# A change to a kernel

A Trainium2 kernel in raw Bass. Each change is traced through the code before it is run; then its result is given, and at the end why.

## The inputs

From the reference program:

~~~python
kernel_name = 'mk_cond_seq_d2_seqx_r2_78c132'
~~~

The reference program's inputs, by name, type and shape:

~~~text
x: float32 [4, 1024, 512]
cond_1024: float32 [4, 512]
L0_cond_ada_w: float32 [512, 3072]
L0_cond_ada_b: float32 [3072]
L0_cond_ssm_w1: float32 [512, 512]
L0_cond_ssm_b1: float32 [512]
L0_cond_ssm_w2: float32 [512, 512]
L0_cond_ssm_b2: float32 [512]
L0_cond_ff_w1: float32 [512, 1024]
L0_cond_ff_b1: float32 [1024]
L0_cond_ff_w2: float32 [1024, 512]
L0_cond_ff_b2: float32 [512]
L1_cond_ln_g: float32 [512]
L1_cond_ln_b: float32 [512]
L1_cond_Wg: float32 [512, 512]
L1_cond_bg: float32 [512]
L1_cond_Wb: float32 [512, 512]
L1_cond_bb: float32 [512]
L1_cond_Wqkv: float32 [1536, 512]
L1_cond_bqkv: float32 [1536]
L1_cond_Wp: float32 [512, 512]
L1_cond_bp: float32 [512]
L1_cond_W1: float32 [2048, 512]
L1_cond_b1: float32 [2048]
L1_cond_W2: float32 [512, 2048]
L1_cond_b2: float32 [512]
~~~

## The kernel

This version passes the check below. Parts that the changes do not touch are left out, as marked.

~~~python
from contextlib import ExitStack
import concourse.bass as bass
from concourse import mybir
P = 128
B, N, D = 4, 1024, 512
T = B * N
FF = 2 * D
H, HD = 16, 32
KT = D // P
FT = FF // P
CH = 512
NCH = T // CH
TT = CH // P
G = B * KT
# ... lines 15 to 20 stand in the diff
ALU = mybir.AluOpType
ACT = mybir.ActivationFunctionType
AX = mybir.AxisListType
SHIFT_MSA, SCALE_MSA, GATE_MSA, SHIFT_MLP, SCALE_MLP, GATE_MLP, GAMMA, BETA, SLN_S, SLN_T = range(10)
TURNED = (SCALE_MSA, SHIFT_MSA, SCALE_MLP, SHIFT_MLP, SLN_S, SLN_T)
SPREAD = (GATE_MSA, GATE_MLP, SLN_S, SLN_T)
# ... lines 27 to 29 left out
HI, LO = 0, 1
TERMS = ((HI, HI), (HI, LO), (LO, HI))
# ... lines 32 to 34 left out
def add_bias(pe, sh, out, row):
    at = BIAS_AT[row // 2]
    pe.matmul(out, sh.ones2[at:at + 2, :], sh.bias_rows[at:at + 2, row % 2, :], start=True, stop=False)
def split_product(pe, out, stationary, moving, start, stop):
    for n, (a, b) in enumerate(TERMS):
        last = pe.matmul(out, stationary(a), moving(b), start=start and n == 0, stop=stop and n == len(TERMS) - 1)
    return last
def wait_apart(eng, passed, waits):
# ... lines 43 to 48 stand in the diff
    with ExitStack() as ctx:
        def sb(name, shape, dt=F32):
            return ctx.enter_context(nc.sbuf_tensor(name, shape, dt))
        def sem(name):
            return ctx.enter_context(nc.semaphore(name))
        RING = 4
        mod_w = sb("mod_w", [P, RING, KT, D])
        cond = sb("cond", [P, KT, B])
        silu = sb("silu", [P, KT, B])
        rows = sb("rows", [B, 10, D])
        lngb4 = sb("lngb4", [B, 2, D])
        br_raw = sb("br_raw", [BIAS_AT[1] + 2, 2, D])
# ... lines 61 to 63 left out
        mv = sb("su_mv", [P, TT, 2])
        ve = sb("su_ve", [P, TT])
        rstd = sb("su_rstd", [P, TT])
        cond_loaded = sem("su_cond_loaded")
        consts_loaded = sem("su_consts_loaded")
        x_loaded = sem("su_x_loaded")
# ... lines 70 to 72 left out
        mod_w_loaded = [sem(f"su_mod_w_loaded{i}") for i in range(RING)]
# ... lines 74 to 89 left out
        def _(sp):
            for n in range(8):
                if n >= RING:
                    sp.wait_ge(row_ps_ready, n - RING + 1)
                src = ada_w[:, n * D:(n + 1) * D] if n < 6 else (wg_t if n == 6 else wb_t)
# ... lines 95 to 98 left out
        def _(act):
# ... lines 100 to 116 left out
        def _(pe):
            pe.wait_ge(silu_ready, 1)
            for n in range(8):
                pe.wait_ge(mod_w_loaded[n % RING], 16 * (n // RING + 1))
# ... lines 121 to 133 left out
        def _(dve):
# ... lines 135 to 137 left out
            for n, at in enumerate(BIAS_AT):
                pair = slice(at, at + 2)
                nc.vector.tensor_copy(br_hi[pair], br_raw[pair]).then_inc(br_step, 1)
                dve.wait_ge(br_step, n + 1)
                nc.vector.scalar_tensor_tensor(sh.bias_rows[pair], br_hi[pair].bitcast(F32), mask2[pair, 0:1], br_raw[pair], ALU.mult, ALU.add)
            dve.wait_ge(x_loaded, 16)
            for t in range(TT):
                nc.vector.bn_stats(stats[:, t, :], sh.xa[:, t, :]).then_inc(stats_ready, 1)
            for t in range(TT):
                dve.wait_ge(stats_ready, t + 1)
# ... lines 148 to 154 stand in the diff
                    w = (n - 3) // 2
                    dve.wait_ge(w_hi, w + 1)
                    split_in_place(nc.vector, sh, w).then_inc(w_lo, 1)
                dve.wait_ge(row_ps_ready, n + 1)
# ... lines 159 to 161 left out
            nc.vector.tensor_tensor(rows[:, SLN_S, :], rows[:, GAMMA, :], lngb4[:, 0, :], ALU.mult).then_inc(gb_step, 1)
            nc.vector.tensor_tensor(rows[:, SLN_T, :], rows[:, GAMMA, :], lngb4[:, 1, :], ALU.mult).then_inc(gb_step, 1)
# ... lines 164 to 168 left out
        def _(pool):
# ... lines 170 to 174 left out
            nc.gpsimd.tensor_tensor(ve[:], mv[:, :, 1], sh.eps[:, 0], ALU.add).then_inc(ve_ready, 1)
            pool.wait_ge(ve_ready, 2)
            nc.gpsimd.tensor_tensor(rstd[:], ve[:], sh.minus_half[:], ALU.pow).then_inc(rstd_ready, 1)
            pool.wait_ge(gb_step, 3)
            for i, row in enumerate(SPREAD):
                pool.dma_start(sh.rows_d[i], rows[:, row, :]).then_inc(rows_stored, 16)
# ... lines 181 to 184 left out
def l0_stage(nc, sh, x_in, wqkv):
    with ExitStack() as ctx:
        def sb(name, shape, dt=F32):
            return ctx.enter_context(nc.sbuf_tensor(name, shape, dt))
        def sem(name):
# ... lines 190 to 197 stand in the diff
        gate = sb("l0_gate", [P, 2, D])
        stats = sb("l0_stats", [P, 2, TT, 6])
        mv = sb("l0_mv", [P, 2, TT, 2])
        ve = sb("l0_ve", [P, 2, TT])
        rstd = sb("l0_rstd", [P, 2, TT])
        x_loaded = sem("l0_x_loaded")
        gate_loaded = [sem("l0_gate_msa_loaded"), sem("l0_gate_mlp_loaded")]
        xn_ready = [sem("l0_xn1_ready"), sem("l0_xn2_ready")]
        turned = [sem("l0_t1_done"), sem("l0_t2_done")]
# ... lines 207 to 210 left out
        l1_done = sem("l0_l1_done")
# ... lines 212 to 220 left out
        qkv_loaded = [sem(f"l0_qkv{c}_loaded") for c in range(3)]
# ... lines 222 to 242 left out
        block = ctx.enter_context(nc.Block())
        @block.sync
        def _(sp):
            def load_x(s):
                sp.dma_start(x[:], x_v[s]).then_inc(x_loaded, 16)
# ... lines 248 to 255 stand in the diff
                    if parity == 1:
                        load_gate(0, b_next)
                if not first:
                    store(s - 1, 1 - parity)
                    if parity == 0 and not last:
                        load_gate(1, b_next)
            def store(s, slot):
                sp.wait_ge(x2_ready, TT * (s + 1))
                sp.dma_start(x2_v[s], x1[:, slot]).then_inc(x1_free, 16)
            def load_qkv(c):
                dst = sh.w0_raw[:, LO, c, :].rearrange("p (k n) -> p k n", k=KT)
                sp.dma_start(dst, wqkv[c].rearrange("(k p) n -> p k n", p=P)).then_inc(qkv_loaded[c], 16)
# ... lines 268 to 285 left out
        def _(pe):
# ... lines 287 to 363 left out
        def _(act):
# ... lines 365 to 401 left out
        def _(dve):
            def hi_parts(u0, n, dst):
                for i in range(n):
                    dve.wait_ge(gt_full, u0 + i + 1)
                    nc.vector.tensor_copy(dst[:, HI, i, :], gt[:, i % 2, :]).then_inc(gt_hi, 1)
            def ln_stats(which, s, src):
                s = s - (1 - which)
                for t in range(TT):
                    nc.vector.bn_stats(stats[:, which, t, :], src[:, t, :]).then_inc(stats_ready[which], 1)
                for t in range(TT):
                    wait_apart(dve, sh.dve_passed, [(stats_ready[which], TT * s + t + 1)])
                    nc.vector.bn_aggr(mv[:, which, t, :], stats[:, which, t, :]).then_inc(mv_ready[which], 1)
            def ln_apply(which, s, src):
                dve.wait_ge(rstd_ready[which], s + which)
                for t in range(TT):
                    if which == 1 and not (isinstance(s, int) and s == 0):
                        dve.wait_ge(turned[which], TT * (s - 1) + t + 1)
                    nc.vector.tensor_scalar(xn[which][:, t, :], src[:, t, :], mv[:, which, t, 0:1], rstd[:, which, t:t + 1],
                                            ALU.subtract, ALU.mult).then_inc(xn_ready[which], 1)
            def residual(which, s, half, src, dst, done, ready):
                for t in range(TT):
                    dve.wait_ge(done, TT * s + t + 1)
                    nc.vector.tensor_tensor(half[t][:], half[t][:], gate[:, which, :], ALU.mult).then_inc(gated[which], 1)
                    dve.wait_ge(gated[which], TT * s + t + 1)
                    nc.vector.tensor_tensor(dst[:, t, :], half[t][:], src[:, t, :], ALU.add).then_inc(ready, 1)
# ... lines 427 to 429 left out
            def step(s, parity, b, b_prev, first, last):
                lo, hi = banks(parity, 0), banks(parity, 1)
                hi_parts(uses(s, U_L1), KT, ht)
                if first:
                    for n in range(2, 4):
# ... lines 435 to 451 stand in the diff
                if not last:
                    hi_parts(uses(s, U_T1), KT, nt)
                hi_parts(uses(s, U_F1 - (KT if last else 0)), FT, hf)
            nc.vector.memset(ve[:], 0.0).then_inc(x1_free, 32)
            hi_parts(uses(None, U_T1), KT, nt)
# ... lines 457 to 466 left out
        def _(pool):
# ... lines 468 to 472 left out
            def inv_std(which, s):
                s = s - (1 - which)
                pool.wait_ge(mv_ready[which], TT * (s + 1))
                nc.gpsimd.tensor_tensor(ve[:, which, :], mv[:, which, :, 1], sh.eps[:, 0], ALU.add).then_inc(ve_ready[which], 1)
                pool.wait_ge(ve_ready[which], s + 1)
                nc.gpsimd.tensor_tensor(rstd[:, which, :], ve[:, which, :], sh.minus_half[:], ALU.pow).then_inc(rstd_ready[which], 1)
# ... lines 479 to 497 left out
def qkv_stage(nc, sh):
    with ExitStack() as ctx:
        def sb(name, shape, dt=F32):
            return ctx.enter_context(nc.sbuf_tensor(name, shape, dt))
        def sem(name):
            return ctx.enter_context(nc.semaphore(name))
        NM = 2 * KT
        w = sh.w0[:, :, 0:3].rearrange("p a c (k n) -> p a c k n", k=KT)
        x = [sh.xa, sb("qk_x", [P, TT, D])]
        xn = sb("qk_xn", [P, TT, D])
        nt = sb("qk_nt", [P, 2, 2, KT, CH], F32R)
# ... lines 509 to 512 left out
        mv = sb("qk_mv", [P, TT, 2])
        ve = sb("qk_ve", [P, TT])
        rstd = sb("qk_rstd", [P, TT])
        x_loaded = [sem("qk_x_loaded0"), sem("qk_x_loaded1")]
# ... lines 517 to 519 left out
        turned = sem("qk_turned")
# ... lines 521 to 523 left out
        qk_free = sem("qk_qk_free")
# ... lines 525 to 530 left out
        def _(sp):
            def load_x(s, slot):
                sp.dma_start(x[slot][:], x_v[s]).then_inc(x_loaded[slot], 16)
            def step(b, half):
                s = 2 * b + half
                for m in range(NM):
                    sp.wait_ge(qk_lo, NM * s + m + 1)
                    dst = sh.qk_d[m // KT, :, KT * b + m % KT, :, half * CH:(half + 1) * CH]
                    sp.dma_start(dst.rearrange("h p n -> p h n"), qk[:, m].bitcast(F32)).then_inc(qk_free, 16)
            load_x(1, 1)
            with sp.Fori(0, B - 1) as b:
                for half in range(2):
# ... lines 543 to 551 stand in the diff
                if lo is not None:
                    pe.wait_ge(qk_lo, lo)
                for t in range(TT):
                    pe.wait_ge(xn_ready, TT * s + t + 1)
                    for k in range(KT):
                        last = pe.transpose(ps[k][:, t * P:(t + 1) * P], xn[:, t, k * P:(k + 1) * P], sh.ident[:])
                    last.then_inc(turned, 1)
            def step(s, parity, last):
                pe.wait_ge(gt_hi, KT * (s + 1))
                pe.wait_ge(gt_lo, KT * (s + 1))
                for m in range(NM):
# ... lines 563 to 570 left out
                for t in range(TT):
                    pe.wait_ge(qk_lo, NM * s + KT + t + 1)
# ... lines 573 to 585 left out
        def _(act):
# ... lines 587 to 620 left out
        def _(dve):
# ... lines 622 to 658 left out
        def _(pool):
            def inv_std(s):
                pool.wait_ge(mv_ready, TT * (s + 1))
                nc.gpsimd.tensor_tensor(ve[:], mv[:, :, 1], sh.eps[:, 1], ALU.add).then_inc(ve_ready, 1)
                pool.wait_ge(ve_ready, s + 1)
                nc.gpsimd.tensor_tensor(rstd[:], ve[:], sh.minus_half[:], ALU.pow).then_inc(rstd_ready, 1)
            def lo_parts(s, parity):
                for k in range(KT):
                    pool.wait_ge(gt_hi, KT * s + k + 1)
                    nc.gpsimd.tensor_tensor(nt[:, parity, LO, k, :], gt[:, k % 2, :],
                                            nt[:, parity, HI, k, :].bitcast(F32), ALU.subtract).then_inc(gt_lo, 1)
# ... lines 670 to 677 left out
                lo_parts(2 * b + 1, 1)
def attention_stage(nc, sh, wp_t):
    with ExitStack() as ctx:
        def sb(name, shape, dt=F32):
# ... lines 682 to 688 stand in the diff
        LEAD = 13
        SWITCH = STEPS - LEAD
# ... lines 691 to 696 stand in the diff
        probs = sb("at_probs", [P, 4, HG, CH])
        psum2 = sb("at_pair", [P, 2, HG, CH])
        av_sb = sb("at_av_sb", [P, QH, CH])
        den_sb = sb("at_den_sb", [P, QH, CH])
        rden = sb("at_rden", [P, QH, CH])
        out = sb("at_out", [P, QH, CH])
        mrow = sb("at_mrow", [P, QH, UNITS])
# ... lines 704 to 710 stand in the diff
        e_done, max_done = sem("at_e_done"), sem("at_max_done")
        neg_ready = sem("at_neg_ready")
        negt_done, negt_taken = sem("at_negt_done"), sem("at_negt_taken")
        av_done, av_taken = sem("at_av_done"), sem("at_av_taken")
        pair_ready = sem("at_pair_ready")
        den_done, den_taken = sem("at_den_done"), sem("at_den_taken")
        rden_ready = sem("at_rden_ready")
        out_ready = sem("at_out_ready")
        wp_loaded, wp_split = sem("at_wp_loaded"), sem("at_wp_split")
        out_free = [sem("at_out_free0"), sem("at_out_free1")]
        et = sh.ps[0:2]
# ... lines 722 to 738 stand in the diff
            whose, at = (g + 1, (slot + 1) % RING) if i >= SWITCH else (g, slot)
            n = 2 * ((i - SWITCH) % STEPS)
            return [(whose, at, (n + a) // UNITS, (n + a) % UNITS, QH * UNITS * whose + n + a) for a in range(2)]
        FIRST_UNITS = 2 * LEAD
# ... lines 743 to 756 stand in the diff
                for part in range(2):
                    dst = qs[96 + part:97 + part, slot, half].bitcast(F32).rearrange("o j (c q) -> o (j c) q", q=P)
                    sp.dma_start(dst, neg_t[part * UNITS:(part + 1) * UNITS, :]).then_inc(negm_loaded, 16)
            def store(g, half):
# ... lines 761 to 769 stand in the diff
                if with_next:
# ... lines 771 to 784 stand in the diff
                g, slot, half, u, n = unit
                j, c = u // TT, u % TT
                if keys == 0 and not (isinstance(n, int) and n < 2):
                    pe.wait_ge(max_done, n - 1)
                pe.matmul(e_ps[u % 2][:, keys, :], qs[0:96, slot, half, j, c * P:(c + 1) * P],
                          ks[0:96, slot, j, keys * CH:(keys + 1) * CH], start=True, stop=True).then_inc(e_done, 1)
            def turn_neg(g, half):
                pe.wait_ge(neg_ready, 2 * halves(g, half))
                if not (isinstance(g, int) and g == 0):
                    pe.wait_ge(den_taken, halves(g, half) - 2)
                pe.transpose(den_ps[0:2 * UNITS, 0:P], neg[:].rearrange("p a n -> p (a n)"), sh.ident[:]).then_inc(negt_done, 1)
            def energies(g, slot, i, j):
                if not (isinstance(g, int) and HG * (STEPS * g + i) + j < 2):
                    pe.wait_ge(exp_done, HG * (STEPS * g + i) + j - 1)
                pe.matmul(et[j % 2][:], ks[0:98, slot, j, (i % KC) * P:(i % KC + 1) * P],
                          qs[0:98, slot, i // KC, j, :], start=True, stop=True).then_inc(et_done, 1)
            def av(g, slot, i):
                kc = i % KC
                pe.wait_ge(exp_done, HG * (STEPS * g + i + 1))
                if kc == 0 and not (isinstance(g, int) and g == 0 and i == 0):
                    pe.wait_ge(av_taken, QH * g + i // KC)
                for j in range(HG):
                    rows = slice(HD * j, HD * (j + 1))
                    last = pe.matmul(av_ps[rows, :], v[:, slot, kc, rows], probs[:, kc % 4, j, :],
                                     start=kc == 0, stop=kc == KC - 1)
                last.then_inc(av_done, 1)
            def den(g, pair, turned=None):
                pe.wait_ge(pair_ready, PAIRS * g + pair + 1)
                n = pair % (KC // 2)
                if n == 0 and not (isinstance(g, int) and g == 0 and pair == 0):
                    pe.wait_ge(den_taken, QH * g + pair // (KC // 2))
                if turned is not None:
                    pe.wait_ge(negt_taken, turned)
                for j in range(HG):
                    rows = slice(HD * j, HD * (j + 1))
                    last = pe.matmul(den_ps[rows, :], sh.ones_col[:], psum2[:, pair % 2, j, :],
                                     start=n == 0, stop=n == KC // 2 - 1)
                last.then_inc(den_done, 1)
            def group(g, slot, nth=None, first=False, load=True, with_next=True):
                nxt = (slot + 1) % RING
                prev = (slot + 2) % RING
                for i in range(STEPS):
                    if i % KC == 0:
                        pe.wait_ge(negm_loaded, 32 * halves(g, i // KC))
                    if with_next and i == SWITCH:
                        pe.wait_ge(stack_loaded[nxt], LOADS * (nth + 1))
                    products = [(unit, keys) for unit in units_of_step(g, slot, i, with_next) for keys in range(2)]
                    if i % 2 == 1:
                        products += [(unit, 0) for unit in units_of_step(g, slot, i + 1, with_next)[0:1]]
                        behind = (1, 1, 1, 2)
                    elif first and i == 0:
                        behind = (2, 0, 1, 1)
                    else:
                        products = products[1:]
                        behind = (1, 0, 1, 1)
                    for j in range(HG):
                        energies(g, slot, i, j)
                        for product in products[sum(behind[:j]):sum(behind[:j + 1])]:
                            max_unit(*product)
                        if j == 1:
                            if i >= 1:
                                av(g, slot, i - 1)
                            elif not first:
                                av(g - 1, prev, STEPS - 1)
                    if i % 2 == 0:
                        if i >= 4:
                            turned = {4: halves(g, 1), 12: halves(g + 1, 0) if with_next else None}.get(i)
                            den(g, (i - 4) // 2, turned)
                        elif not first:
                            den(g - 1, PAIRS - 2 + i // 2)
                    if i == TURN[1]:
                        turn_neg(g, 1)
# ... lines 857 to 872 stand in the diff
                act.wait_ge(negt_done, halves(g, half))
                if not (isinstance(g, int) and g == 0 and half == 0):
                    act.wait_ge(negm_loaded, 32 * (halves(g, half) - 1))
                nc.scalar.copy(neg_t[:], den_ps[0:2 * UNITS, 0:P]).then_inc(negt_taken, 1)
            def take_av(g, half):
                act.wait_ge(av_done, STEPS * g + KC * (half + 1))
                if not (isinstance(g, int) and g == 0):
                    act.wait_ge(out_ready, halves(g, half) - 2)
                nc.scalar.activation(av_sb[:, half], av_ps[:], ACT.Copy, scale=SOFTMAX_SCALE).then_inc(av_taken, 1)
            def take_den(g, half):
                act.wait_ge(den_done, KC // 2 * halves(g, half))
                if not (isinstance(g, int) and g == 0):
                    act.wait_ge(rden_ready, PIECES * (halves(g, half) - 2))
                nc.scalar.copy(den_sb[:, half], den_ps[:]).then_inc(den_taken, 1)
            def group(g, slot, nth=None, first=False, load=True, with_next=True):
                for i in range(STEPS):
                    if not (first and i < 4):
                        act.wait_ge(av_done, STEPS * g + i - 3)
                        act.wait_ge(pair_ready, PAIRS * g + (i - 4) // 2 + 1)
                    for j in range(HG):
                        act.wait_ge(et_done, HG * (STEPS * g + i) + j + 1)
                        nc.scalar.activation(probs[:, i % 4, j, :], et[j % 2][:], ACT.Exp).then_inc(exp_done, 1)
                        if j == 1 and i == KC:
                            take_av(g, 0)
                        if j == 1 and i == 0 and not first:
                            take_av(g - 1, 1)
                    if i == 2 and not first:
                        take_den(g - 1, 1)
                    if i == KC + 2:
                        take_den(g, 0)
                    if i == TURN[1]:
                        take_neg(g, 1)
                    if with_next and i == TURN[0]:
                        take_neg(g + 1, 0)
            act.dma_start(wp_raw[:], wp_t.rearrange("(k p) n -> p k n", p=P)).then_inc(wp_loaded, 16)
            act.wait_ge(wp_loaded, 16)
            nc.scalar.copy(sh.wp[:, HI], wp_raw[:]).then_inc(wp_split, 1)
# ... lines 910 to 914 left out
        def _(dve):
            def take_max(g, slot, half, u, n):
                dve.wait_ge(e_done, 2 * (n + 1))
                nc.vector.tensor_reduce(mrow[:, half, u:u + 1], e_ps[u % 2], AX.XY, ALU.max).then_inc(max_done, 1)
            def negate_max(g, half):
                dve.wait_ge(max_done, UNITS * halves(g, half))
                if not (isinstance(g, int) and g == 0 and half == 0):
                    dve.wait_ge(negt_done, halves(g, half) - 1)
                nc.vector.tensor_scalar(neg[:, HI, :].bitcast(F32R), mrow[:, half], -1.0, None, ALU.mult).then_inc(neg_ready, 1)
                dve.wait_ge(neg_ready, 2 * halves(g, half) - 1)
                nc.vector.scalar_tensor_tensor(neg[:, LO, :], mrow[:, half], -1.0, neg[:, HI, :], ALU.mult, ALU.subtract).then_inc(neg_ready, 1)
            def invert(g, half, piece):
                if piece == 0:
                    dve.wait_ge(den_taken, halves(g, half))
                    if not (isinstance(g, int) and g == 0):
                        dve.wait_ge(out_ready, halves(g, half) - 2)
                cols = slice(piece * PC, (piece + 1) * PC)
                nc.vector.reciprocal(rden[:, half, cols], den_sb[:, half, cols]).then_inc(rden_ready, 1)
            def group(g, slot, nth=None, first=False, load=True, with_next=True):
                for i in range(STEPS):
                    units = units_of_step(g, slot, i, with_next)
# ... lines 936 to 942 stand in the diff
                        take_max(*unit)
                    if i == TURN[1] - 1:
                        negate_max(g, 1)
                    if with_next and i == TURN[0] - 1:
                        negate_max(g + 1, 0)
            nc.vector.memset(ks[96:98].bitcast(F32), 1.0).then_inc(ones_ready, 1)
# ... lines 949 to 962 stand in the diff
                pool.wait_ge(av_taken, halves(g, half))
                pool.wait_ge(rden_ready, PIECES * halves(g, half))
# ... lines 965 to 971 stand in the diff
                    if not (first and pair < 2):
                        pool.wait_ge(den_done, PAIRS * g + pair - 1)
                    a = 2 * pair % 4
                    nc.gpsimd.tensor_tensor(psum2[:, pair % 2], probs[:, a], probs[:, a + 1], ALU.add).then_inc(pair_ready, 1)
# ... lines 976 to 1004 stand in the diff
        stats_ready, mv_ready = sem("o_stats_ready"), sem("o_mv_ready")
        ve_ready, rstd_ready, shift_ready = sem("o_ve_ready"), sem("o_rstd_ready"), sem("o_shift_ready")
        neg_mean_ready = sem("o_neg_mean_ready")
        z_norm, z_scaled = sem("o_z_norm"), sem("o_z_scaled")
# ... lines 1009 to 1012 left out
        x_v = sh.x2_d.rearrange("(s t p) d -> s p t d", s=NCH, p=P)
        y_v = y_out.rearrange("(s t p) d -> s p t d", s=NCH, p=P)
        def chunks(eng, chunk):
# ... lines 1016 to 1024 left out
        def _(sp):
            def load_a(b, half):
                for k in range(KT):
                    sp.dma_start(a_f[:, half, k], sh.at_d[KT * b + k, :, half * CH:(half + 1) * CH]).then_inc(a_loaded[half], 16)
            def load_x(b, half):
                sp.dma_start(x[:, half], x_v[2 * b + half]).then_inc(x_loaded[half], 16)
            def load_st(b, half):
                for i in range(2):
                    sp.dma_start(st[:, half, i], sh.rows_d[2 + i, b].partition_broadcast(P)).then_inc(st_loaded[half], 16)
            def chunk(s, b, half, first=False, last=False):
                if not last:
                    sp.wait_ge(a_lo, (KT - 1) * (s + 1))
                    sp.wait_ge(a_lo_last, s + 1)
                    load_a(b + 1, half)
                    sp.wait_ge(h1_ready, TT * (s + 1))
                    load_x(b + 1, half)
                if not (isinstance(s, int) and s == 0):
                    store(s - 1, 1 - half)
                    if not (isinstance(s, int) and s == NCH - 1):
                        load_st(b + half, 1 - half)
# ... lines 1045 to 1054 stand in the diff
                sp.wait_ge(z_free[half], 16 * (B + 1))
        @block.tensor
        def _(pe):
            def chunk(s, b, half, first=False, last=False):
                if not first:
# ... lines 1060 to 1072 left out
        def _(act):
            def hi_parts(s, b, half, first):
                act.wait_ge(a_loaded[half], 16 * KT * (b + 1))
                if not first:
                    act.wait_ge(p_done, TT * (s - 1))
                for k in range(KT):
                    nc.scalar.copy(a_s[:, half, HI, k], a_f[:, half, k]).then_inc(a_hi, 1)
# ... lines 1080 to 1091 left out
        def _(dve):
# ... lines 1093 to 1095 left out
            def finish(s, half):
                for t in range(TT):
                    dve.wait_ge(z_scaled, TT * s + t + 1)
                    dve.wait_ge(h1t_ready, TT * s + t + 1)
                    nc.vector.tensor_tensor(z[:, half, t, :], z[:, half, t, :], h1[:, half, t, :], ALU.add).then_inc(y_ready, 1)
# ... lines 1101 to 1140 left out
        def _(pool):
# ... lines 1142 to 1146 left out
            def chunk(s, b, half, first=False, last=False):
# ... lines 1148 to 1159 left out
                for t in range(TT):
                    pool.wait_ge(z_norm, TT * s + t + 1)
                    nc.gpsimd.tensor_tensor(h1[:, half, t, :], h1[:, half, t, :], st[:, half, 1, :], ALU.add).then_inc(h1t_ready, 1)
# ... lines 1163 to 1165 left out
def build(nc, x, cond_t, ada_w, wg_t, wb_t, row_bias, lngb, colpack, biasrows, neg_mask, ident, w1, w2, fw1, fw2, wqkv, wp_t, y,
          stages=5):
    with ExitStack() as ctx:
        sh = Shared()
        def sb(name, shape, dt=F32):
            return ctx.enter_context(nc.sbuf_tensor(name, shape, dt))
        sh.psum = ctx.enter_context(nc.psum_tensor("banks", [P, 8, CH], F32))
        sh.ps = [sh.psum[:, i] for i in range(8)]
        sh.ident = sb("ident_sb", [P, P])
        sh.cols = sb("cols", [P, NCOL])
        sh.mod = sb("mod", [P, len(TURNED), KT, B])
        sh.ones2 = sb("ones2", [BIAS_AT[1] + 2, P], F32R)
        sh.bias_rows = sb("bias_rows", [BIAS_AT[1] + 2, 2, D], F32R)
        sh.ff_loaded = [ctx.enter_context(nc.semaphore(f"ff{n}_loaded")) for n in range(4)]
        sh.ones_col = sb("ones_col", [P, HD])
        sh.minus_half = sb("minus_half", [P, TT])
        sh.eps = sb("eps", [P, 2, TT])
        sh.act_passed, sh.dve_passed, sh.pe_passed = (ctx.enter_context(nc.semaphore(f"{e}_passed")) for e in ("act", "dve", "pe"))
        sh.biasrows_in = biasrows
        sh.rows_d = nc.dram_tensor("rows_scratch", [len(SPREAD), B, D], F32, kind="Internal").ap()
        sh.x2_d = nc.dram_tensor("x2_scratch", [T, D], F32, kind="Internal").ap()
        sh.qk_d = nc.dram_tensor("qk_scratch", [2, 2, G, P, N], F32, kind="Internal").ap()
        sh.v_d = nc.dram_tensor("v_scratch", [G, P, KC, P], F32, kind="Internal").ap()
        sh.at_d = nc.dram_tensor("attn_scratch", [G, P, N], F32, kind="Internal").ap()
# ... lines 1190 to 1206 stand in the diff
            out_stage(nc, sh, y)
def layout(i):
    import numpy as np
    a = {k: np.asarray(v) for k, v in i.items()}
    f = "L0_cond_", "L1_cond_"
    cols = lambda v: v.reshape(-1, P).T
    by_kind = a[f[1] + "Wqkv"].reshape(D, 3, D)
    b_kind = a[f[1] + "bqkv"].reshape(D, 3)
    out = {
        "x": a["x"].reshape(T, D),
        "cond_t": a["cond_1024"].T.reshape(KT, P, B).transpose(1, 0, 2),
# ... lines 1218 to 1244 left out
~~~

## The check

Each version is built for the chip and then run in the instruction-level simulator with its race detector on. The run must end, and the outputs must be finite and agree with the reference within bounds. A version can fail by a data race, a semaphore race, a deadlock, NaN or inf, wrong values, a read of memory that it has not written, or a refusal by the build. The simulator fills memory that was never written with NaN and refuses most reads of bytes that still belong to an earlier tile. The race detector takes semaphore waits and drains, with what follows from them, as order. Queue order serves between TensorE's matmuls and transposes, except in the row-tile case below; on another engine it does not order a compute instruction's write after an earlier compute instruction's read, whatever the distance. It also counts as data races, when nothing orders them, two engines on one PSUM bank and 32-partition quadrant, reads included; two matmuls from different row tiles of one tiling mode into one bank and quadrant; and two Pool instructions in which different Q7 cores both read or both write the same 16 partitions, the cores being counted from each operand's start partition. A wait on an engine's compute instruction covers its earlier compute instructions. Most reads of SBUF or PSUM bytes last written under another tensor's name are refused, padding included.

## Change 1, to the kernel above

~~~diff
--- before.py
+++ after.py
@@ -15,6 +15,8 @@
 HG = P // HD
 KC = N // P
 QH = N // CH
+RING = 3
+STACK_LOADS = 9
 L0_EPS, L1_EPS = 1e-6, 1e-5
 F32 = mybir.dt.float32
 F32R = mybir.dt.float32r
@@ -43,6 +45,23 @@
     for semaphore, value in waits:
         eng.wait_ge(semaphore, value)
     eng.sem_inc(passed, 1)
+def early(nc, *specs):
+    with ExitStack() as ctx:
+        return [ctx.enter_context(nc.sbuf_tensor(*spec)) for spec in specs]
+def load_stack(eng, sh, qs, ks, g, slot):
+    for row, part in enumerate((HI, LO, HI)):
+        src = sh.qk_d[1, part, g].rearrange("(j d) n -> d j n", d=HD)
+        eng.dma_start(ks[HD * row:HD * (row + 1), slot].bitcast(F32), src).then_inc(sh.stack_loaded[slot], 16)
+    for half in range(QH):
+        for row, part in enumerate((HI, HI, LO)):
+            src = sh.qk_d[0, part, g, :, half * CH:(half + 1) * CH].rearrange("(j d) n -> d j n", d=HD)
+            eng.dma_start(qs[HD * row:HD * (row + 1), slot, half].bitcast(F32), src).then_inc(sh.stack_loaded[slot], 16)
+def load_projection_input(eng, sh, a_f, x, st, b, half):
+    for k in range(KT):
+        eng.dma_start(a_f[:, half, k], sh.at_d[KT * b + k, :, half * CH:(half + 1) * CH]).then_inc(sh.a_loaded[half], 16)
+    eng.dma_start(x[:, half], sh.x2_d[b * N + half * CH:b * N + (half + 1) * CH].rearrange("(t p) d -> p t d", p=P)).then_inc(sh.x_loaded[half], 16)
+    for i in range(2):
+        eng.dma_start(st[:, half, i], sh.rows_d[2 + i, b].partition_broadcast(P)).then_inc(sh.st_loaded[half], 16)
 def split_in_place(eng, sh, n):
     return eng.tensor_tensor(sh.w0[:, LO, n, :], sh.w0_raw[:, LO, n, :], sh.w0[:, HI, n, :].bitcast(F32), ALU.subtract)
 def setup_stage(nc, sh, x_in, cond_t, ada_w, wg_t, wb_t, row_bias, lngb, colpack, neg_mask, ident_in, weights):
@@ -148,7 +167,7 @@
                 nc.vector.bn_aggr(mv[:, t, :], stats[:, t, :]).then_inc(mv_ready, 1)
             dve.wait_ge(rstd_ready, 1)
             for t in range(TT):
-                nc.vector.tensor_scalar(sh.xa[:, t, :], sh.xa[:, t, :], mv[:, t, 0:1], rstd[:, t:t + 1],
+                nc.vector.tensor_scalar(sh.xn1[:, t, :], sh.xa[:, t, :], mv[:, t, 0:1], rstd[:, t:t + 1],
                                         ALU.subtract, ALU.mult).then_inc(xn_ready, 1)
             for n in range(8):
                 if n in (3, 5):
@@ -190,8 +209,8 @@
             return ctx.enter_context(nc.semaphore(name))
         x = sh.xa
         x1 = sb("l0_x1", [P, 2, TT, D])
-        nt = sb("l0_nt", [P, 2, KT, CH], F32R)
-        xn = [x, sb("l0_xn", [P, TT, D])]
+        nt = sh.nt
+        xn = [sh.xn1, sb("l0_xn", [P, TT, D])]
         ht = sb("l0_ht", [P, 2, KT, CH], F32R)
         hf = sb("l0_hf", [P, 2, FT, CH], F32R)
         gt = sb("l0_gt", [P, 2, CH])
@@ -248,8 +267,6 @@
             def load_gate(which, b):
                 sp.dma_start(gate[:, which, :], sh.rows_d[which, b].partition_broadcast(P)).then_inc(gate_loaded[which], 16)
             def step(s, parity, b_next, first, last):
-                sp.wait_ge(turned[0], TT * (s + 1))
-                load_x(s)
                 if not last:
                     sp.wait_ge(x1_ready, TT * (s + 1))
                     load_x(s + 1)
@@ -435,17 +452,17 @@
                         dve.wait_ge(ff_hi, n - 1)
                         split_in_place(nc.vector, sh, n).then_inc(ff1_lo, 1)
                 dve.wait_ge(gate_loaded[0], 16 * (b + 1))
-                dve.wait_ge(x_loaded, 16 * (2 * s + 1))
                 dve.wait_ge(x1_free, 16 * (s + 1))
                 residual(0, s, hi, x, x1[:, parity], l2_done, x1_ready)
                 dve.wait_ge(x1_ready, TT * (s + 1))
                 ln_stats(1, s, x1[:, parity])
                 ln_apply(1, s, x1[:, parity])
                 if not last:
-                    dve.wait_ge(x_loaded, 16 * (2 * s + 2))
+                    dve.wait_ge(x_loaded, 16 * (s + 1))
                     ln_stats(0, s + 1, x)
                 hi_parts(uses(s, U_T2), KT, ht)
                 if not last:
+                    dve.wait_ge(l1_done, KT * (s + 1))
                     ln_apply(0, s + 1, x)
                 if not first:
                     second_residual(s - 1, 1 - parity, lo, b_prev)
@@ -543,9 +560,12 @@
                     sp.wait_ge(xn_ready, TT * (2 * b + half + 1))
                     load_x(2 * b + half + 2, half)
                     step(b, half)
+            sp.wait_ge(qk_free, 16 * NM * 3)
+            load_stack(sp, sh, sh.early_qs, sh.early_ks, 0, RING - 1)
             step(B - 1, 0)
             step(B - 1, 1)
             sp.wait_ge(qk_free, 16 * NM * (NCH + 1))
+            sp.wait_ge(sh.stack_loaded[RING - 1], 16 * STACK_LOADS)
         @block.tensor
         def _(pe):
             def turn(s, lo=0):
@@ -682,7 +702,6 @@
             return ctx.enter_context(nc.sbuf_tensor(name, shape, dt))
         def sem(name):
             return ctx.enter_context(nc.semaphore(name))
-        RING = 3
         STEPS = QH * KC
         PAIRS = STEPS // 2
         UNITS = HG * TT
@@ -691,6 +710,7 @@
         TURN = (SWITCH + KC, SWITCH)
         PIECES = KC
         PC = CH // PIECES
+        early_inputs = [t for n, t in enumerate(early(nc, *PROJECTION_TILES)) if n != 2]
         qs = sb("at_qs", [P, RING, QH, HG, CH], F32R)
         ks = sb("at_ks", [P, RING, HG, N], F32R)
         v = sb("at_v", [P, RING, KC, P])
@@ -704,7 +724,7 @@
         neg = sb("at_neg", [P, 2, UNITS])
         neg_t = sb("at_neg_t", [2 * UNITS, P])
         wp_raw = sb("at_wp_raw", [P, KT, D])
-        stack_loaded = [sem(f"at_stack_loaded{i}") for i in range(RING)]
+        stack_loaded = sh.stack_loaded
         negm_loaded = sem("at_negm_loaded")
         ones_ready = sem("at_ones_ready")
         et_done, exp_done = sem("at_et_done"), sem("at_exp_done")
@@ -722,17 +742,17 @@
         e_ps = [sh.psum[:, 2:4], sh.psum[:, 4:6]]
         av_ps, den_ps = sh.ps[6], sh.ps[7]
         SOFTMAX_SCALE = float(D) ** -0.5
-        LOADS = 16 * 10
+        LOADS = 16 * (STACK_LOADS + 1)
         def halves(g, h):
             return QH * g + h + 1
         def groups(eng, group):
-            group(0, 0, nth=0, first=True)
+            group(0, 2, nth=0, first=True)
             with eng.Fori(0, 4) as k:
                 for i in range(RING):
-                    group(3 * k + i + 1, (i + 1) % RING, nth=k + (i + 2) // RING)
-            group(13, 1, nth=4)
-            group(14, 2, nth=5, load=False)
-            group(15, 0, load=False, with_next=False)
+                    group(3 * k + i + 1, i, nth=k + (i + 2) // RING)
+            group(13, 0, nth=4)
+            group(14, 1, nth=5, load=False)
+            group(15, 2, load=False, with_next=False)
         def units_of_step(g, slot, i, with_next):
             if i >= SWITCH and not with_next:
                 return []
@@ -743,14 +763,10 @@
         block = ctx.enter_context(nc.Block())
         @block.sync
         def _(sp):
-            def load_stack(g, slot):
-                for row, part in enumerate((HI, LO, HI)):
-                    src = sh.qk_d[1, part, g].rearrange("(j d) n -> d j n", d=HD)
-                    sp.dma_start(ks[HD * row:HD * (row + 1), slot].bitcast(F32), src).then_inc(stack_loaded[slot], 16)
-                for half in range(QH):
-                    for row, part in enumerate((HI, HI, LO)):
-                        src = sh.qk_d[0, part, g, :, half * CH:(half + 1) * CH].rearrange("(j d) n -> d j n", d=HD)
-                        sp.dma_start(qs[HD * row:HD * (row + 1), slot, half].bitcast(F32), src).then_inc(stack_loaded[slot], 16)
+            def load_group(g, slot):
+                load_stack(sp, sh, qs, ks, g, slot)
+                load_v(g, slot)
+            def load_v(g, slot):
                 sp.dma_start(v[:, slot], sh.v_d[g]).then_inc(stack_loaded[slot], 16)
             def place_neg(g, slot, half):
                 sp.wait_ge(negt_taken, halves(g, half))
@@ -761,9 +777,15 @@
                 sp.wait_ge(out_ready, halves(g, half))
                 sp.dma_start(sh.at_d[g, :, half * CH:(half + 1) * CH], out[:, half]).then_inc(out_free[half], 16)
             def group(g, slot, nth=None, first=False, load=True, with_next=True):
+                if not with_next:
+                    sp.wait_ge(av_done, STEPS * g)
+                    for half in range(QH):
+                        sp.wait_ge(out_free[half], 16 * (KT + 1))
+                    for half in range(QH):
+                        load_projection_input(sp, sh, *early_inputs, 0, half)
                 if not first and load:
                     sp.wait_ge(av_done, STEPS * g)
-                    load_stack(g + 2, (slot + 2) % RING)
+                    load_group(g + 2, (slot + 2) % RING)
                 place_neg(g, slot, 1)
                 if not first:
                     store(g - 1, 0)
@@ -771,14 +793,18 @@
                     place_neg(g + 1, (slot + 1) % RING, 0)
                 if not first:
                     store(g - 1, 1)
-            for g in range(RING):
-                load_stack(g, g)
-            place_neg(0, 0, 0)
+            load_v(0, RING - 1)
+            load_group(1, 0)
+            place_neg(0, RING - 1, 0)
+            load_group(2, 1)
             groups(sp, group)
             for half in range(QH):
                 store(G - 1, half)
             for half in range(QH):
                 sp.wait_ge(out_free[half], 16 * (G + 1))
+                sp.wait_ge(sh.a_loaded[half], 16 * KT)
+                sp.wait_ge(sh.x_loaded[half], 16)
+                sp.wait_ge(sh.st_loaded[half], 32)
         @block.tensor
         def _(pe):
             def max_unit(unit, keys):
@@ -857,16 +883,20 @@
                     if with_next and i == TURN[0]:
                         turn_neg(g + 1, 0)
             pe.wait_ge(ones_ready, 1)
-            pe.wait_ge(stack_loaded[0], LOADS)
+            pe.wait_ge(stack_loaded[RING - 1], 16 * STACK_LOADS)
             for n in range(FIRST_UNITS):
                 if n == UNITS + 2:
                     turn_neg(0, 0)
                 for keys in range(2):
-                    max_unit((0, 0, n // UNITS, n % UNITS, n), keys)
+                    max_unit((0, RING - 1, n // UNITS, n % UNITS, n), keys)
+            pe.wait_ge(stack_loaded[RING - 1], LOADS)
             groups(pe, group)
-            av(G - 1, 0, STEPS - 1)
+            av(G - 1, RING - 1, STEPS - 1)
             den(G - 1, PAIRS - 2)
-            den(G - 1, PAIRS - 1)
+            for n in (2, 3):
+                for j in range(HG):
+                    last = pe.matmul(den_ps[HD * j:HD * (j + 1), :], sh.ones_col[:], probs[:, n, j, :], start=False, stop=n == 3)
+            last.then_inc(den_done, 1)
         @block.scalar
         def _(act):
             def take_neg(g, half):
@@ -936,7 +966,8 @@
                     for unit in units[0:1]:
                         take_max(*unit)
                     if i >= 12:
-                        invert(g, 0, i - 12)
+                        for piece in ([i - 12] if with_next else [2 * (i - 12), 2 * (i - 12) + 1]):
+                            invert(g, 0, piece)
                     elif not first:
                         invert(g - 1, *((1, i - 4) if i >= 4 else (0, i + 4)))
                     for unit in units[1:2]:
@@ -949,14 +980,17 @@
             nc.vector.memset(rden[:], 1.0).then_inc(out_free[0], 16)
             nc.vector.memset(den_sb[:], 1.0).then_inc(out_free[1], 16)
             for n in range(FIRST_UNITS):
-                take_max(0, 0, n // UNITS, n % UNITS, n)
+                take_max(0, RING - 1, n // UNITS, n % UNITS, n)
                 if n == UNITS - 1:
                     negate_max(0, 0)
             groups(dve, group)
-            for piece in range(4, PIECES):
-                invert(G - 1, 0, piece)
             for piece in range(PIECES):
                 invert(G - 1, 1, piece)
+            dve.wait_ge(rden_ready, PIECES * halves(G - 1, 1))
+            dve.wait_ge(av_taken, halves(G - 1, 1))
+            dve.wait_ge(out_free[1], 16 * G)
+            dve.wait_ge(out_ready, halves(G - 1, 0))
+            nc.vector.tensor_tensor(out[:, 1], av_sb[:, 1], rden[:, 1], ALU.mult).then_inc(out_ready, 1)
         @block.gpsimd
         def _(pool):
             def finish(g, half):
@@ -965,7 +999,7 @@
                 pool.wait_ge(out_free[half], 16 * (g + 1))
                 nc.gpsimd.tensor_tensor(out[:, half], av_sb[:, half], rden[:, half], ALU.mult).then_inc(out_ready, 1)
             def group(g, slot, nth=None, first=False, load=True, with_next=True):
-                for pair in range(PAIRS):
+                for pair in range(PAIRS if with_next else PAIRS - 1):
                     if pair in (1, 5) and not first:
                         finish(g - 1, pair // 4)
                     pool.wait_ge(exp_done, HG * (STEPS * g + 2 * pair + 2))
@@ -976,29 +1010,25 @@
             pool.wait_ge(wp_split, 1)
             nc.gpsimd.tensor_tensor(sh.wp[:, LO], wp_raw[:], sh.wp[:, HI].bitcast(F32), ALU.subtract)
             groups(pool, group)
-            for half in range(QH):
-                finish(G - 1, half)
+            finish(G - 1, 0)
+PROJECTION_TILES = (("_a", [P, 2, KT, CH], F32), ("_x", [P, 2, TT, D], F32), ("_as", [P, 2, 2, KT, CH], F32R),
+                    ("_st", [P, 2, 2, D], F32))
 def out_stage(nc, sh, y_out):
     with ExitStack() as ctx:
         def sb(name, shape, dt=F32):
             return ctx.enter_context(nc.sbuf_tensor(name, shape, dt))
         def sem(name):
             return ctx.enter_context(nc.semaphore(name))
-        a_f = sb("o_a", [P, 2, KT, CH])
-        a_s = sb("o_as", [P, 2, 2, KT, CH], F32R)
-        x = sb("o_x", [P, 2, TT, D])
+        a_f, x, a_s, st = (sb("o" + name, shape, dt) for name, shape, dt in PROJECTION_TILES)
         h1 = sb("o_h1", [P, 2, TT, D])
         z = sb("o_z", [P, 2, TT, D])
-        st = sb("o_st", [P, 2, 2, D])
         stats = sb("o_stats", [P, TT, 6])
         mv = sb("o_mv", [P, TT, 2])
         ve = sb("o_ve", [P, TT])
         rstd = sb("o_rstd", [P, TT])
         neg_mean = sb("o_neg_mean", [P, TT])
         shift = sb("o_shift", [P, TT])
-        a_loaded = [sem("o_a_loaded0"), sem("o_a_loaded1")]
-        x_loaded = [sem("o_x_loaded0"), sem("o_x_loaded1")]
-        st_loaded = [sem("o_st_loaded0"), sem("o_st_loaded1")]
+        a_loaded, x_loaded, st_loaded = sh.a_loaded, sh.x_loaded, sh.st_loaded
         a_hi, a_lo, a_lo_last = sem("o_a_hi"), sem("o_a_lo"), sem("o_a_lo_last")
         p_done = sem("o_p_done")
         h1_ready = sem("o_h1_ready")
@@ -1045,10 +1075,6 @@
             def store(s, half):
                 sp.wait_ge(y_ready, TT * (s + 1))
                 sp.dma_start(y_v[s], z[:, half]).then_inc(z_free[half], 16)
-            for half in range(2):
-                load_a(0, half)
-                load_x(0, half)
-                load_st(0, half)
             chunks(sp, chunk)
             store(NCH - 1, 1)
             for half in range(2):
@@ -1190,17 +1216,25 @@
         weights = [w1.rearrange("(k p) n -> p k n", p=P), w2.rearrange("(k p) n -> p k n", p=P)]
         weights += [fw1[256 * i:256 * (i + 1)].rearrange("(k p) n -> p k n", p=P) for i in range(2)]
         weights += [fw2[512 * i:512 * (i + 1)].rearrange("(k p) n -> p k n", p=P) for i in range(2)]
+        sh.stack_loaded = [ctx.enter_context(nc.semaphore(f"stack_loaded{i}")) for i in range(RING)]
+        sh.a_loaded, sh.x_loaded, sh.st_loaded = ([ctx.enter_context(nc.semaphore(f"o_{n}_loaded{i}")) for i in range(2)]
+                                                  for n in ("a", "x", "st"))
+        sh.early_qs, sh.early_ks = early(nc, ("early_qs", [P, RING, QH, HG, CH], F32R), ("early_ks", [P, RING, HG, N], F32R))
         with ExitStack() as l0:
             with nc.sbuf_tensor("l0_weights_raw", [P, 2, 6, 2048], F32) as raw:
                 sh.w0_raw = raw
             sh.w0 = l0.enter_context(nc.sbuf_tensor("l0_weights", [P, 2, 6, 2048], F32R))
             sh.xa = l0.enter_context(nc.sbuf_tensor("chunk_in", [P, TT, D], F32))
-            setup_stage(nc, sh, x, cond_t, ada_w, wg_t, wb_t, row_bias, lngb, colpack, neg_mask, ident, weights)
-            if stages >= 2:
-                l0_stage(nc, sh, x, wqkv)
+            with ExitStack() as first:
+                with nc.sbuf_tensor("l0_nt_raw", [P, 2, TT, D], F32) as raw:
+                    sh.xn1 = raw[:, LO]
+                sh.nt = first.enter_context(nc.sbuf_tensor("l0_nt", [P, 2, KT, CH], F32R))
+                setup_stage(nc, sh, x, cond_t, ada_w, wg_t, wb_t, row_bias, lngb, colpack, neg_mask, ident, weights)
+                if stages >= 2:
+                    l0_stage(nc, sh, x, wqkv)
             if stages >= 3:
                 qkv_stage(nc, sh)
-        sh.wp = sb("wp", [P, 2, KT, D], F32R)
+        sh.wp = ctx.enter_context(nc.sbuf_tensor("wp", [P, 2, KT, D], F32R, side="right"))
         if stages >= 4:
             attention_stage(nc, sh, wp_t)
         if stages >= 5:
~~~

### Trace

1. Hunks in order.
   - Module constants RING = 3 and STACK_LOADS = 9.
   - Helpers `early`, `load_stack`, `load_projection_input`.
   - Setup: the normalised chunk 0 goes to `sh.xn1` instead of `sh.xa`.
   - l0: `nt = sh.nt`, `xn[0] = sh.xn1`; the reload of x is removed; `x_loaded` counts change; a wait on `l1_done` is added.
   - qkv: `load_stack` into `early_qs`/`early_ks` slot 2, plus waits on `qk_free` and `stack_loaded[2]`.
   - Attention: shared semaphores, slots rotated to start at 2, `load_v`/`load_group`, early projection loads in group 15, the last denominator pair taken straight from `probs`, the last `invert` pieces moved, the last product on VectorE.
   - out_stage: tiles from PROJECTION_TILES, preloads removed.
   - build: new semaphores, `early_qs`/`early_ks`, the `l0_nt_raw` alias, `wp` on the right side.

2. l0, x. The old step reloaded x because the normalisation overwrote it. Now `sh.xa` stays raw, and `residual(0, s, ...)` reads it. `load_x(s + 1)` follows `x1_ready >= TT*(s+1)`, so the residual has read x. At s = 0 it brings `x_loaded` to 16, and DVE waits for 16*(0+1) = 16. In general one load per chunk matches 16*(s+1). The removed waits go with the removed loads. Closed.

3. l0, xn1 over nt. `raw[:, LO]` is bytes 8K to 16K of a [2, 4, 512] fp32 area, which is `nt[:, LO]`. Can `ln_apply(0, s+1)` overwrite the lo parts while L1 of chunk s still reads them? The new `dve.wait_ge(l1_done, KT * (s + 1))` waits for L1 of that chunk. In reverse, the lo parts of nt should follow the four transposes, because each bank k collects columns from every t and DVE's hi copy waits `gt_full`. The lines by which ACT waits for `turned` are left out. The xn1 write and transposes use the raw handle and nt uses its own, so each read follows a write under its own name. No fault printed.

4. qkv early load, addresses. `early_qs` is 3*2*4*512*4 = 48K per partition at the base, and slot 2 is 32K to 48K. `early_ks` is 3*4*1024*4 = 48K from 48K, and slot 2 is 80K to 96K. `w0` takes 0 to 96K at the same base: HI blocks of 8K from 0, LO blocks from 48K. qkv uses blocks 0:3, which are 0 to 24K and 48K to 72K. The early bytes are blocks 4 and 5 of each part, dead after l0. No overlap.

5. qkv early load, order. Group 0 needs the DRAM stores of s = 0 and 1. `qk_free >= 16*NM*3` = 384, against the closing 16*NM*(NCH+1), means a preset of 128 plus two chunks. Could later DMAs fill the count? It stands after the loop has issued s = 5, which needed `qk_lo` of chunk 5. That presupposes reuse of the single `qk` buffer, hence completed earlier stores; those reuse waits are left out. Completion is waited by `stack_loaded[2] >= 144` at the end of the stage. Timing gives no fault.

6. Who writes the bytes that attention reads first? The group 0 stack is written as `ks[HD*row:...]` and `qs[...]` of the helper's arguments, namely `sh.early_ks` and `sh.early_qs`, tensors named "early_ks" and "early_qs". In attention the tiles are new: `qs = sb("at_qs", ...)` and `ks = sb("at_ks", ...)`. Does anything rewrite slot 2 under the new names? Before group 0, SP does `load_v(0, RING - 1)`, `load_group(1, 0)`, `place_neg(0, RING - 1, 0)` and `load_group(2, 1)`. Rows 0:96 of slot 2 are written by none of these; `place_neg` and the memset of `ks[96:98]` touch only rows 96 and up. The first `load_group` into slot 2 is for group 3.

7. The first read: PE waits `stack_loaded[RING - 1] >= 144`, already met, then `max_unit((0, 2, 0, 0, 0), 0)` runs `pe.matmul(e_ps[0][:, 0, :], qs[0:96, 2, 0, 0, 0:128], ks[0:96, 2, 0, 0:512], ...)`. The addresses agree: `early` freed its area, `wp` moved to the right side, and `at_qs` starts at the same left base. The values are therefore the intended ones, but the bytes were last written under "early_qs" and "early_ks". The check refuses most reads of bytes last written under another tensor's name. Every schedule reaches this read.

8. Could the aliasing be the one already used for w0? There, `split_in_place` reads `sh.w0_raw` for the raw data and `sh.w0[:, HI]` for the rounded data, each by its own handle. The new stack crosses handles, so that pattern does not cover it.

9. The projection input is built the same way. `early(nc, *PROJECTION_TILES)` writes "_a", "_x", "_st"; out_stage reads "o_a", "o_x", "o_st". The same refusal would come at `nc.scalar.copy(a_s..., a_f[:, half, k])`. The order is fine: `_a` covers qs slot 0, `_x` slot 1, and `_st` (64K to 72K) ks slot 1. Groups 13 and 14 used those slots, and `av_done >= 16*15` covers them. `out_free >= 80` means the preset plus four stores, so at_d 0 to 3 exist.

10. Slot rotation. Group 3k+1+i uses slot i. For i = 1, the next slot 2 holds group 3k+3, its (k+2)th use, and nth = k + 1 gives LOADS*(k+2). Group 14 waits LOADS*6 on slot 2, used by 0, 3, 6, 9, 12, 15. Correct. Group 0's nine early loads plus v make 160.

11. Last group. Pool adds 7 pairs; `den(G-1, 6)` needs 8*15+7. The final matmuls read probs slots 2 and 3 (i = 14, 15), behind `av(G-1, 2, 15)`, which waits for `exp_done` 4*256. `den_done` reaches 4*32 = 128, as `take_den` wants. The last DVE product waits `out_free[1] >= 256` (preset 16 plus 15 stores) and `out_ready >= 31`, then raises it to 32. The last half-0 pieces 0 to 7 fall at i = 12 to 15 after `take_den` at i = 10. No cycle.

12. Weighing: counts, addresses and orders close where printed. The certain fault, met first, is PE's read of `at_qs`/`at_ks` slot 2, whose bytes were written as `early_qs`/`early_ks`; the out_stage inputs would be second. No PSUM, semaphore or space fault precedes it in the printed lines. The forecast is a refused read of another tensor's bytes at the first energy matmul of attention.

Verdict before the run: it reads memory that it has not written, or goes out of bounds (chance of passing: 14 in 100).

### Result

The version read memory that it had not written, or went out of bounds.

~~~text
RuntimeError: Attempt to read data for sbuf tensor at_qs (id: 58) accessed memory that's potentially conflicting with
  - early_qs (line 50, 
~~~

## Trying a fix

Steps 6 and 7 found it: `at_qs (id: 58)` is the attention handle PE reads in slot 2, and `early_qs` (line 50) is the handle that wrote it; the message is cut there. Step 9 names the same slip for `_a`, `_x` and `_st`. One handle must write and read each.

~~~diff
--- before.py
+++ after.py
@@ -711,7 +711,9 @@
         PIECES = KC
         PC = CH // PIECES
-        early_inputs = [t for n, t in enumerate(early(nc, *PROJECTION_TILES)) if n != 2]
-        qs = sb("at_qs", [P, RING, QH, HG, CH], F32R)
-        ks = sb("at_ks", [P, RING, HG, N], F32R)
+        sh.projection = early(nc, *PROJECTION_TILES)
+        early_inputs = [t for n, t in enumerate(sh.projection) if n != 2]
+        sb("at_qs", [P, RING, QH, HG, CH], F32R)
+        sb("at_ks", [P, RING, HG, N], F32R)
+        qs, ks = sh.early_qs, sh.early_ks
         v = sb("at_v", [P, RING, KC, P])
         probs = sb("at_probs", [P, 4, HG, CH])
@@ -1020,5 +1022,7 @@
         def sem(name):
             return ctx.enter_context(nc.semaphore(name))
-        a_f, x, a_s, st = (sb("o" + name, shape, dt) for name, shape, dt in PROJECTION_TILES)
+        for name, shape, dt in PROJECTION_TILES:
+            sb("o" + name, shape, dt)
+        a_f, x, a_s, st = sh.projection
         h1 = sb("o_h1", [P, 2, TT, D])
         z = sb("o_z", [P, 2, TT, D])
~~~

Attention now reads and writes the stack through `early_qs` and `early_ks`, and the last stage uses the handles that filled its inputs. The `at_` and `o_` allocations stay only to reserve the same bytes, so the space total is unchanged. The risk is an allocation base that differs between stages, or a race in the last group or in left-out lines that the refused read hid. The printed counts and addresses speak for a pass. Chance of passing: 77 in 100.

The patched version passed the check.

The run confirms that the patched version passes, stack and projection inputs together; neither hunk ran alone, so the second refusal foreseen in step 9 is not proven, and no chip ran it. The patch adds no wait and moves no data: the addresses and instructions stay as before, and only the name check falls quiet. It gives up no part of the change. The printed code shows no further place to mend.

## Why change 1 failed

The deciding rule is the check's own: most reads of bytes last written under another tensor's name are refused, even where the address and the data are the intended ones. Before the change, `load_stack` stood inside attention and wrote the same `qs` and `ks` that PE read, and out_stage loaded its own tiles.

By the code a chip would read the intended values: the addresses coincide, and the wait for `16 * STACK_LOADS` = 144 orders the nine loads before the read. Only the checker objects; the failing version on a chip was not run.

The trace in hindsight. Steps 6 and 7 decided it. The second fault, foreseen in step 9, was never seen in a run, because the patch mended it together with the first. Steps 3 and 5 rested on left-out lines, the ACT waits for `turned` and the reuse waits of `qk`. The patched version leaves those parts and the counts of steps 10 and 11 unchanged, and its pass settles their doubts for the simulator only.

To carry over. When a load is moved ahead into an earlier stage through a tensor of its own, check that the later stage reads those bytes through the same handle and not through a new tensor at the same address, and that the bytes stay reserved for as long as they are in use, as the placeholders do here.
